# A change to a kernel

A Trainium2 kernel in raw Bass. Each change is traced through the code before it is run; then its result is given, and at the end why.

## The inputs

From the reference program:

~~~python
kernel_name = 'mk_xattn_seq_d1_seqx_r4_5ea32c'
_drawn_inputs = setup_inputs
def setup_inputs(seed: int=0):
    np.random.seed(seed)
    _w = jnp.asarray
    def _rec_inputs():
        import jax
        import jax.numpy as jnp
        _rk = jax.random.key(seed)
        x = -0.000125 + 0.9999 * jax.random.normal(jax.random.fold_in(_rk, 1), (32, 128, 1024), jnp.float32)
        _lenS = 128 - jax.random.randint(jax.random.fold_in(_rk, 7), (32,), 0, max(1, 128 // 4) + 1, jnp.int32)
        _lenS2 = 128 - jax.random.randint(jax.random.fold_in(_rk, 8), (32,), 0, max(1, 128 // 4) + 1, jnp.int32)
        _ctx_4096P = jax.random.normal(jax.random.fold_in(_rk, 11), (32, 16, 1024), jnp.float32)
        _ctx_4096c = jax.random.dirichlet(jax.random.fold_in(_rk, 511), 0.3 * jnp.ones((16,), jnp.float32), (32, 128))
        _ctx_4096t = jnp.einsum('bsk,bkd->bsd', _ctx_4096c, _ctx_4096P)
        _ctx_4096t = _ctx_4096t * jax.lax.rsqrt(jnp.mean(jnp.square(_ctx_4096t)) + 1e-12) * 0.953939
        ctx_4096 = -1.52775e-05 + 0.999936 * (_ctx_4096t + 0.3 * jax.random.normal(jax.random.fold_in(_rk, 611), (32, 128, 1024), jnp.float32))
        return (x, ctx_4096)
    x, ctx_4096 = _rec_inputs()
    def _L0_xattn_setup():
        import jax, jax.numpy as jnp
        import numpy as np
        NUM_HEADS = 8
        EPS = 1e-05
        def _conv1x1(W, b, t):
            return jnp.einsum('oc,bcl->bol', W, t) + b[None, :, None]
        key = jax.random.key(seed)
        ks = jax.random.split(key, 12)
        B, C, E, L = (16, 128, 128, 1024)
        s = lambda k, shape, sc=1.0: jax.random.normal(k, shape, dtype=jnp.float32) * sc
        return {'x': s(ks[0], (B, E, L)), 'y': s(ks[1], (B, C, L)), 'Wq': s(ks[2], (E, C), 0.02), 'bq': jnp.zeros((E,), jnp.float32), 'Wk': s(ks[3], (E, C), 0.02), 'bk': jnp.zeros((E,), jnp.float32), 'Wv': s(ks[4], (E, E), 0.02), 'bv': jnp.zeros((E,), jnp.float32), 'Wo': s(ks[5], (E, E), 0.02), 'bo': jnp.zeros((E,), jnp.float32), 'gn_w': jnp.ones((E,), jnp.float32), 'gn_b': jnp.zeros((E,), jnp.float32)}
    _L0_xattn_all = _L0_xattn_setup()
    _L0_xattn_in = {k: v for k, v in _L0_xattn_all.items() if k in ('Wq', 'bq', 'Wk', 'bk', 'Wv', 'bv', 'Wo', 'bo', 'gn_w', 'gn_b')}
    del _L0_xattn_all
    return {'x': x, 'ctx_4096': ctx_4096, 'L0_xattn_Wq': _L0_xattn_in['Wq'], 'L0_xattn_bq': _L0_xattn_in['bq'], 'L0_xattn_Wk': _L0_xattn_in['Wk'], 'L0_xattn_bk': _L0_xattn_in['bk'], 'L0_xattn_Wv': _L0_xattn_in['Wv'], 'L0_xattn_bv': _L0_xattn_in['bv'], 'L0_xattn_Wo': _L0_xattn_in['Wo'], 'L0_xattn_bo': _L0_xattn_in['bo'], 'L0_xattn_gn_w': _L0_xattn_in['gn_w'], 'L0_xattn_gn_b': _L0_xattn_in['gn_b']}
def setup_inputs(seed=0):
    import zlib
    import numpy as np
    out = dict(_drawn_inputs(seed))
    spreads = {'L0_xattn_bq': (0.0, 0.575),
     'L0_xattn_bk': (0.0, 0.575),
     'L0_xattn_bv': (0.0, 0.678),
     'L0_xattn_bo': (0.0, 0.1),
     'L0_xattn_gn_w': (1.0, 0.2),
     'L0_xattn_gn_b': (0.0, 0.1)}
    factors = {'ctx_4096': 4.089, 'L0_xattn_Wq': 2.903, 'L0_xattn_Wk': 2.724}
    for name, (base, spread) in spreads.items():
        noise = np.random.default_rng([zlib.crc32(name.encode()), seed]).standard_normal(out[name].shape)
        drawn = base * np.exp(spread * noise) if base else spread * noise
        out[name] = jnp.asarray(drawn.astype(out[name].dtype))
    for name, factor in factors.items():
        out[name] = (out[name] * factor).astype(out[name].dtype)
    return out
~~~

## The kernel

This version passes the check below.

~~~python
from contextlib import ExitStack
import concourse.bass as bass
from concourse import mybir
ALU = mybir.AluOpType
ACT = mybir.ActivationFunctionType
F32 = mybir.dt.float32
F32R = mybir.dt.float32r
HEADS = 8
EPS = 1e-5
OFF_HEAD = 1e30
SLOTS = 4
LAGS = 5
EARLY = 2
WARM_UP = 8
FILL = 1
def xattn_groupnorm_kernel(nc, x, yT, weights, biases, columns, out):
    B, E, L = x.shape
    C = yT.shape[2]
    P = 128
    assert E == P and C == P and L % (4 * P) == 0 and B % SLOTS == 0
    DH = E // HEADS
    CH = L // P
    HALF = L // 2
    HCH = CH // 2
    HL = 2 * C + 2
    SCALE = float(E) ** -0.5
    with ExitStack() as ctx:
        def sb(name, shape, dt=F32):
            return ctx.enter_context(nc.sbuf_tensor(name, shape, dt))
        def ps(name, shape, dt=F32):
            return ctx.enter_context(nc.psum_tensor(name, shape, dt))
        def sem(name):
            return ctx.enter_context(nc.semaphore(name))
        y_sb = sb("y_sb", [P, SLOTS, CH, C])
        x_sb = sb("x_sb", [P, SLOTS, L])
        out_sb = sb("out_sb", [P, SLOTS, L])
        hl_sb = sb("hl_sb", [P, SLOTS, CH, HL], F32R)
        lsuma = sb("lsuma", [P, CH // 4, C])
        lsumb = sb("lsumb", [P, CH // 4, C])
        lsum2 = sb("lsum2", [P, CH // 4, C])
        lsum = sb("lsum", [P, 2, C], F32R)
        b2_sb = sb("b2_sb", [P, 2, C], F32R)
        g_sb = sb("g_sb", [P, 2, C])
        s_sb = sb("s_sb", [P, 2])
        high_sb = sb("high_sb", [P, EARLY])
        p_sb = sb("p_sb", [P, 2, E])
        sbk_sb = sb("sbk_sb", [P, 2, E])
        sc_sb = sb("sc_sb", [P, 2, E])
        a_sb = sb("a_sb", [P, 2, E])
        r_sb = sb("r_sb", [P, 2, E])
        m_sb = sb("m_sb", [P, 2, E + 1])
        smin = sb("smin", [P, 2])
        zsum = sb("zsum", [P, 2])
        zinv = sb("zinv", [P, 2])
        bn = sb("bn", [P, 2, 2, 6])
        mv = sb("mv", [P, 2, 2])
        colsum = sb("colsum", [P, 2])
        st_in = sb("st_in", [P, 2, 3])
        cp = sb("cp", [P, 2])
        nvar = sb("nvar", [P, 2])
        veps = sb("veps", [P, 2])
        rstd = sb("rstd", [P, 2])
        wshift = sb("wshift", [P, 2])
        gain = sb("gain", [P, 3])
        shift = sb("shift", [P, 3])
        w_in = sb("w_in", [P, 4, P])
        wkT, woT, wv = w_in[:, 1, :], w_in[:, 2, :], w_in[:, 3, :]
        wqT = sb("wqT", [P, P])
        ident = sb("ident", [P, P + 1])
        ident_r = sb("ident_r", [P, P], F32R)
        onesn = sb("onesn", [P, P])
        ones_r = sb("ones_r", [P, 2], F32R)
        mask = sb("mask", [P, HEADS, DH])
        diag = sb("diag", [P, 2, E])
        bqB = sb("bqB", [P, E])
        bkB = sb("bkB", [P, E])
        bq_col = sb("bq_col", [P, 1])
        k0 = sb("k0", [P, E])
        cols = sb("cols", [P, 6])
        bq_raw, bk_raw, bv, bo, gn_w, gn_b = cols[:, 0:1], cols[:, 1:2], cols[:, 2:3], cols[:, 3:4], cols[:, 4:5], cols[:, 5:6]
        nhalf = sb("nhalf", [P, 1])
        warm = sb("warm", [P, 1])
        g_ps = ps("g_ps", [P, 512])
        ps_ps = ps("ps_ps", [P, 4, P])
        rm_ps = ps("rm_ps", [P, 512])
        st_ps = ps("st_ps", [P, 512])
        o_ps = ps("o_ps", [P, 2, L])
        row_ps = rm_ps[:, 0:2 * E].rearrange("p (v e) -> p v e", v=2)
        p_ps, sc_ps, r_ps, m_ps = ps_ps[:, 0, :], ps_ps[:, 1, :], rm_ps[:, 0:P], rm_ps[:, 256:256 + E + 1]
        s_ps = g_ps[:, 2 * C:2 * C + 1]
        early_ps = st_ps[:, 4:4 + 2 * EARLY]
        o_last = [g_ps[:, :], ps_ps[:, :, :].rearrange("p a b -> p (a b)")]
        y_in = [sem(f"y_in{k}") for k in range(SLOTS)]
        x_in = [sem(f"x_in{k}") for k in range(SLOTS)]
        out_done = [sem(f"out_done{k}") for k in range(SLOTS)]
        w_loaded = sem("w_loaded")
        c_loaded = sem("c_loaded")
        const_pool = sem("const_pool")
        const_dve = sem("const_dve")
        rows_ready = sem("rows_ready")
        bq_copied = sem("bq_copied")
        bk_copied = sem("bk_copied")
        wq_scaled = sem("wq_scaled")
        k0_ready = sem("k0_ready")
        h_ready = sem("h_ready")
        l_ready = sem("l_ready")
        lsuma_ready = sem("lsuma_ready")
        lsumb_ready = sem("lsumb_ready")
        lsum2_ready = sem("lsum2_ready")
        lsum_ready = sem("lsum_ready")
        hl_ready = sem("hl_ready")
        b2_copied = sem("b2_copied")
        g_ready = sem("g_ready")
        g_copied = sem("g_copied")
        s_copied = sem("s_copied")
        high_copied = sem("high_copied")
        low_ready = sem("low_ready")
        p_ready = sem("p_ready")
        p_copied = sem("p_copied")
        sbk_ready = sem("sbk_ready")
        sc_ready = sem("sc_ready")
        smin_ready = sem("smin_ready")
        exp_done = sem("exp_done")
        zinv_ready = sem("zinv_ready")
        a_ready = sem("a_ready")
        r_ready = sem("r_ready")
        r_copied = sem("r_copied")
        m_ready = sem("m_ready")
        m_copied = sem("m_copied")
        o_ready = sem("o_ready")
        bn_done = sem("bn_done")
        mv_ready = sem("mv_ready")
        pivot_ready = sem("pivot_ready")
        dev_ready = sem("dev_ready")
        q_ready = sem("q_ready")
        st_ready = sem("st_ready")
        nvar_ready = sem("nvar_ready")
        veps_ready = sem("veps_ready")
        rstd_ready = sem("rstd_ready")
        wshift_ready = sem("wshift_ready")
        affine_ready = sem("affine_ready")
        affine_dve = sem("affine_dve")
        normed = sem("normed")
        normed_dve = sem("normed_dve")
        LAST = B - 1
        def live(b):
            return 0 <= b < B
        def loads(b):
            return 16 * (b // SLOTS + 1)
        def batch(dram, b):
            return dram[bass.ds(b, 1)].rearrange("a p l -> p (a l)")
        def half_of(half):
            return slice(half * HALF, (half + 1) * HALF)
        def o_half(b, half):
            return o_last[half] if b == LAST else o_ps[:, b % 2, half_of(half)]
        block = ctx.enter_context(nc.Block())
        @block.sync
        def _(sp):
            def load_y(b):
                if not live(b):
                    return
                if b >= SLOTS:
                    sp.wait_ge(l_ready, 2 * (b - SLOTS + 1))
                sp.dma_start(y_sb[:, b % SLOTS, :, :].rearrange("p j c -> p (j c)"),
                             yT[bass.ds(b, 1)].rearrange("a (p j) c -> p (a j c)", p=P)).then_inc(y_in[b % SLOTS], 16)
            def load_x(b):
                if not live(b):
                    return
                if b >= SLOTS:
                    sp.wait_ge(o_ready, 2 * (b - SLOTS + 1))
                sp.dma_start(x_sb[:, b % SLOTS, :], batch(x, b)).then_inc(x_in[b % SLOTS], 16)
            def store(b):
                if not live(b):
                    return
                if b == LAST:
                    sp.wait_ge(normed_dve, 1)
                    sp.dma_start(batch(out, b)[:, half_of(1)], out_sb[:, b % SLOTS, half_of(1)]).then_inc(out_done[b % SLOTS], 16)
                    return
                sp.wait_ge(normed, b + 1)
                sp.dma_start(batch(out, b), out_sb[:, b % SLOTS, :]).then_inc(out_done[b % SLOTS], 16)
            for b in range(SLOTS):
                load_y(b)
            for t in range(B + LAGS):
                if t >= 1:
                    load_y(t + SLOTS - 1)
                load_x(t)
                store(t - 5)
            for k in range(SLOTS):
                sp.wait_ge(out_done[k], 16 * (B // SLOTS + (k == LAST % SLOTS)))
        @block.gpsimd
        def _(pool):
            nc.gpsimd.memset(nhalf[:, :], -0.5).then_inc(const_pool, 1)
            nc.gpsimd.memset(ident[:, 0:P], 0.0).then_inc(const_pool, 1)
            nc.gpsimd.memset(mask[:, :, :], 0.0).then_inc(const_pool, 1)
            pool.wait_ge(const_pool, 3)
            nc.gpsimd.affine_select(out=ident[:, 0:P], in_=ident[:, 0:P], compare_op=ALU.not_equal, fill=1.0,
                                    base=0, pattern=[[-1, P]], channel_multiplier=1).then_inc(const_pool, 1)
            nc.gpsimd.affine_select(out=mask[:, :, :], in_=mask[:, :, :], compare_op=ALU.is_ge, fill=OFF_HEAD,
                                    base=0, pattern=[[-DH, HEADS], [0, DH]], channel_multiplier=1).then_inc(const_pool, 1)
            pool.wait_ge(const_pool, 5)
            nc.gpsimd.affine_select(out=mask[:, :, :], in_=mask[:, :, :], compare_op=ALU.is_ge, fill=OFF_HEAD,
                                    base=DH - 1, pattern=[[DH, HEADS], [0, DH]], channel_multiplier=-1).then_inc(const_pool, 1)
            def low(b, half):
                return hl_sb[:, b % SLOTS, half * HCH:(half + 1) * HCH, C:2 * C].bitcast(F32)
            def fold_first(b):
                if not EARLY <= b < B:
                    return
                n = b - EARLY
                pool.wait_ge(l_ready, 2 * b + 1)
                if n >= 1:
                    pool.wait_ge(lsum2_ready, n)
                part = low(b, 0)
                nc.gpsimd.tensor_tensor(lsuma[:, :, :], part[:, 0:HCH // 2, :], part[:, HCH // 2:HCH, :],
                                        ALU.add).then_inc(lsuma_ready, 1)
            def fold_second(b):
                if not EARLY <= b < B:
                    return
                n = b - EARLY
                pool.wait_ge(l_ready, 2 * b + 2)
                if n >= 1:
                    pool.wait_ge(lsum2_ready, n)
                part = low(b, 1)
                nc.gpsimd.tensor_tensor(lsumb[:, :, :], part[:, 0:HCH // 2, :], part[:, HCH // 2:HCH, :],
                                        ALU.add).then_inc(lsumb_ready, 1)
            def fold_sum(b):
                if not EARLY <= b < B:
                    return
                n = b - EARLY
                pool.wait_ge(lsuma_ready, n + 1)
                pool.wait_ge(lsumb_ready, n + 1)
                if n >= 1:
                    pool.wait_ge(lsum_ready, n)
                nc.gpsimd.tensor_tensor(lsum2[:, :, :], lsuma[:, :, :], lsumb[:, :, :], ALU.add).then_inc(lsum2_ready, 1)
            def fold_last(b):
                if not EARLY <= b < B:
                    return
                n = b - EARLY
                pool.wait_ge(lsum2_ready, n + 1)
                if n >= 2:
                    pool.wait_ge(g_ready, b - 1)
                nc.gpsimd.tensor_tensor(lsum[:, b % 2, :], lsum2[:, 0, :], lsum2[:, 1, :], ALU.add).then_inc(lsum_ready, 1)
            def inverse_deviation(b):
                if not live(b):
                    return
                pool.wait_ge(veps_ready, b + 1)
                if b >= 2:
                    pool.wait_ge(affine_ready, b - 1)
                nc.gpsimd.tensor_tensor(rstd[:, b % 2:b % 2 + 1], veps[:, b % 2:b % 2 + 1], nhalf[:, :], ALU.pow).then_inc(rstd_ready, 1)
            fold_second(2)
            fold_first(2)
            fold_sum(2)
            fold_last(2)
            fold_first(3)
            for t in range(4, B + LAGS):
                inverse_deviation(t - 5)
                fold_second(t - 1)
                fold_sum(t - 1)
                fold_last(t - 1)
                fold_first(t)
        @block.scalar
        def _(act):
            act.wait_ge(const_pool, 1)
            nc.scalar.activation(warm[:, :], nhalf[:, :], ACT.Exp)
            act.dma_start(cols[:, :], columns).then_inc(c_loaded, 16)
            act.dma_start(w_in[:, :, :].rearrange("p w c -> p (w c)"), weights).then_inc(w_loaded, 16)
            def round_half(b, half):
                if not live(b):
                    return
                if half == 0:
                    act.wait_ge(y_in[b % SLOTS], loads(b))
                    if b >= SLOTS:
                        act.wait_ge(g_ready, b - SLOTS + 1)
                chunks = slice(half * HCH, (half + 1) * HCH)
                nc.scalar.copy(hl_sb[:, b % SLOTS, chunks, 0:C], y_sb[:, b % SLOTS, chunks, :]).then_inc(h_ready, 1)
            def bias_rows():
                act.wait_ge(rows_ready, 1)
                nc.scalar.copy(bqB[:, :], row_ps[:, 0, :]).then_inc(bq_copied, 1)
                nc.scalar.copy(bkB[:, :], row_ps[:, 1, :]).then_inc(bk_copied, 1)
            def copy_cross(b):
                if not live(b):
                    return
                act.wait_ge(hl_ready, b + 1)
                if b >= 2:
                    act.wait_ge(g_copied, b - 1)
                nc.scalar.copy(b2_sb[:, b % 2, :], g_ps[:, C:2 * C]).then_inc(b2_copied, 1)
            def scale_bk(b):
                if not live(b):
                    return
                if b == 0:
                    act.wait_ge(bk_copied, 1)
                act.wait_ge(s_copied, b + 1)
                if b >= 2:
                    act.wait_ge(sc_ready, b - 1)
                nc.scalar.mul(sbk_sb[:, b % 2, :], bkB[:, :], s_sb[:, b % 2:b % 2 + 1]).then_inc(sbk_ready, 1)
            def exponential(b):
                if not live(b):
                    return
                act.wait_ge(smin_ready, b + 1)
                if b >= 2:
                    act.wait_ge(r_ready, b - 1)
                nc.scalar.activation(a_sb[:, b % 2, :], sc_sb[:, b % 2, :], ACT.Exp, bias=smin[:, b % 2:b % 2 + 1], scale=-1.0,
                                     accum_out=zsum[:, b % 2:b % 2 + 1]).then_inc(exp_done, 1)
            def normalise(b):
                if not live(b):
                    return
                act.wait_ge(zinv_ready, b + 1)
                nc.scalar.mul(a_sb[:, b % 2, :], a_sb[:, b % 2, :], zinv[:, b % 2:b % 2 + 1]).then_inc(a_ready, 1)
            def copy_r(b):
                if not live(b):
                    return
                act.wait_ge(r_ready, b + 1)
                if b >= 2:
                    act.wait_ge(m_ready, b - 1)
                nc.scalar.copy(r_sb[:, b % 2, :], r_ps).then_inc(r_copied, 1)
            def gain_and_shift(b):
                if not 0 <= b < LAST:
                    return
                if b == 0:
                    act.wait_ge(c_loaded, 16)
                act.wait_ge(rstd_ready, b + 1)
                nc.scalar.mul(gain[:, b % 2:b % 2 + 1], gn_w, rstd[:, b % 2:b % 2 + 1])
                act.wait_ge(wshift_ready, b + 1)
                nc.scalar.activation(shift[:, b % 2:b % 2 + 1], wshift[:, b % 2:b % 2 + 1], ACT.Identity,
                                     bias=gn_b, scale=rstd[:, b % 2:b % 2 + 1]).then_inc(affine_ready, 1)
            def output(b):
                if not live(b):
                    return
                if b >= SLOTS:
                    act.wait_ge(out_done[b % SLOTS], loads(b - SLOTS))
                if b == LAST:
                    act.wait_ge(affine_dve, 1)
                    nc.scalar.activation(out_sb[:, b % SLOTS, half_of(0)], o_half(b, 0), ACT.Identity,
                                         bias=shift[:, 2:3], scale=gain[:, 2:3]).then_inc(normed, 1)
                    act.wait_ge(normed, B)
                    act.dma_start(batch(out, b)[:, half_of(0)], out_sb[:, b % SLOTS, half_of(0)]).then_inc(out_done[b % SLOTS], 16)
                    return
                act.wait_ge(affine_ready, b + 1)
                nc.scalar.activation(out_sb[:, b % SLOTS, :], o_ps[:, b % 2, :], ACT.Identity,
                                     bias=shift[:, b % 2:b % 2 + 1], scale=gain[:, b % 2:b % 2 + 1]).then_inc(normed, 1)
            round_half(0, 0)
            round_half(0, 1)
            bias_rows()
            round_half(1, 0)
            copy_cross(0)
            round_half(1, 1)
            round_half(2, 0)
            round_half(2, 1)
            scale_bk(0)
            round_half(3, 0)
            copy_cross(1)
            round_half(3, 1)
            exponential(0)
            normalise(0)
            scale_bk(1)
            copy_r(0)
            copy_cross(2)
            for t in range(4, B):
                exponential(t - 3)
                normalise(t - 3)
                gain_and_shift(t - 5)
                scale_bk(t - 2)
                copy_r(t - 3)
                round_half(t, 0)
                output(t - 5)
                copy_cross(t - 1)
                round_half(t, 1)
            b = LAST
            exponential(b - 2)
            normalise(b - 2)
            scale_bk(b - 1)
            gain_and_shift(b - 4)
            copy_r(b - 2)
            output(b - 4)
            exponential(b - 1)
            copy_cross(b)
            normalise(b - 1)
            scale_bk(b)
            copy_r(b - 1)
            gain_and_shift(b - 3)
            output(b - 3)
            exponential(b)
            normalise(b)
            copy_r(b)
            gain_and_shift(b - 2)
            output(b - 2)
            gain_and_shift(b - 1)
            output(b - 1)
            output(b)
        @block.vector
        def _(dve):
            nc.vector.memset(onesn[:, :], -1.0 / E).then_inc(const_dve, 1)
            nc.vector.memset(ones_r[:, :].bitcast(F32), 1.0).then_inc(const_dve, 1)
            nc.vector.memset(hl_sb[:, :, :, 2 * C:HL].bitcast(F32), 1.0).then_inc(const_dve, 1)
            dve.wait_ge(const_pool, 6)
            nc.vector.tensor_copy(ident_r[:, :], ident[:, 0:P]).then_inc(const_dve, 1)
            dve.wait_ge(c_loaded, 16)
            nc.vector.tensor_scalar(diag[:, 0, :], ident[:, 0:P], bq_raw, SCALE * E, ALU.mult, ALU.mult).then_inc(const_dve, 1)
            nc.vector.tensor_scalar(diag[:, 1, :], ident[:, 0:P], bk_raw, -float(E), ALU.mult, ALU.mult).then_inc(const_dve, 1)
            nc.vector.tensor_scalar(bq_col[:, :], bq_raw, -SCALE * L, None, ALU.mult).then_inc(const_dve, 1)
            def rest_half(b, half):
                if not live(b):
                    return
                chunks = slice(half * HCH, (half + 1) * HCH)
                dve.wait_ge(h_ready, 2 * b + 1 + half)
                nc.vector.tensor_tensor(hl_sb[:, b % SLOTS, chunks, C:2 * C], y_sb[:, b % SLOTS, chunks, :],
                                        hl_sb[:, b % SLOTS, chunks, 0:C].bitcast(F32), ALU.subtract).then_inc(l_ready, 1)
            def scale_wq():
                dve.wait_ge(w_loaded, 16)
                nc.vector.tensor_scalar(wqT[:, :], w_in[:, 0, :], -SCALE, None, ALU.mult).then_inc(wq_scaled, 1)
            def mask_and_bias():
                dve.wait_ge(bk_copied, 1)
                dve.wait_ge(const_dve, 7)
                nc.vector.scalar_tensor_tensor(out=k0[:, :], in0=bkB[:, :], scalar=bq_col[:, :],
                                               in1=mask[:, :, :].rearrange("p h d -> p (h d)"),
                                               op0=ALU.mult, op1=ALU.add).then_inc(k0_ready, 1)
            def add_gram(b):
                if not live(b):
                    return
                dve.wait_ge(g_ready, b + 1)
                if b >= 2:
                    dve.wait_ge(p_ready, b - 1)
                nc.vector.tensor_tensor(g_sb[:, b % 2, :], g_ps[:, 0:C], b2_sb[:, b % 2, :].bitcast(F32), ALU.add).then_inc(g_copied, 1)
            def copy_sum(b):
                if not live(b):
                    return
                dve.wait_ge(g_ready, b + 1)
                if b >= 2:
                    dve.wait_ge(sbk_ready, b - 1)
                if b < EARLY:
                    dve.wait_ge(high_copied, b + 1)
                    dve.wait_ge(low_ready, b + 1)
                    nc.vector.tensor_tensor(s_sb[:, b % 2:b % 2 + 1], early_ps[:, 2 * b:2 * b + 1], high_sb[:, b:b + 1],
                                            ALU.add).then_inc(s_copied, 1)
                else:
                    nc.vector.tensor_copy(s_sb[:, b % 2:b % 2 + 1], s_ps).then_inc(s_copied, 1)
            def copy_high_sum(b):
                dve.wait_ge(g_ready, b + 1)
                nc.vector.tensor_copy(high_sb[:, b:b + 1], s_ps).then_inc(high_copied, 1)
            def add_query_bias(b):
                if not live(b):
                    return
                if b == 0:
                    dve.wait_ge(bq_copied, 1)
                dve.wait_ge(s_copied, b + 1)
                dve.wait_ge(p_ready, b + 1)
                if b >= 2:
                    dve.wait_ge(sc_ready, b - 1)
                nc.vector.scalar_tensor_tensor(out=p_sb[:, b % 2, :], in0=bqB[:, :], scalar=s_sb[:, b % 2:b % 2 + 1],
                                               in1=p_ps, op0=ALU.mult, op1=ALU.add).then_inc(p_copied, 1)
            def minimum(b):
                if not live(b):
                    return
                if b == 0:
                    dve.wait_ge(k0_ready, 1)
                if b >= 2:
                    dve.wait_ge(exp_done, b - 1)
                dve.wait_ge(sc_ready, b + 1)
                nc.vector.tensor_tensor_reduce(out=sc_sb[:, b % 2, :], in0=sc_ps, in1=k0[:, :], scale=1.0,
                                               scalar=3e38, op0=ALU.add, op1=ALU.min,
                                               accum_out=smin[:, b % 2:b % 2 + 1]).then_inc(smin_ready, 1)
            def invert_sum(b):
                if not live(b):
                    return
                dve.wait_ge(exp_done, b + 1)
                nc.vector.reciprocal(zinv[:, b % 2:b % 2 + 1], zsum[:, b % 2:b % 2 + 1]).then_inc(zinv_ready, 1)
            def fold_matrix(b):
                if not live(b):
                    return
                dve.wait_ge(m_ready, b + 1)
                nc.vector.tensor_tensor_reduce(out=m_sb[:, b % 2, 0:E], in0=m_ps[:, 0:E], in1=ident[:, 0:P], scale=1.0,
                                               scalar=0.0, op0=ALU.add, op1=ALU.add, accum_out=colsum[:, b % 2:b % 2 + 1])
                nc.vector.tensor_tensor(m_sb[:, b % 2, E:E + 1], m_ps[:, E:E + 1], bo, ALU.add).then_inc(m_copied, 1)
            def pivot_column(b):
                if not live(b):
                    return
                dve.wait_ge(x_in[b % SLOTS], loads(b))
                dve.wait_ge(m_copied, b + 1)
                nc.vector.scalar_tensor_tensor(out=st_in[:, (b + 1) % 2, 2:3], in0=colsum[:, b % 2:b % 2 + 1],
                                               scalar=x_sb[:, b % SLOTS, 0:1], in1=m_sb[:, b % 2, E:E + 1],
                                               op0=ALU.mult, op1=ALU.add).then_inc(pivot_ready, 1)
            def statistics_of(b, half):
                if not live(b):
                    return
                dve.wait_ge(o_ready, 2 * b + 1 + half)
                nc.vector.bn_stats(bn[:, b % 2, half, :], o_half(b, half)).then_inc(bn_done, 1)
            def aggregate(b):
                if not live(b):
                    return
                dve.wait_ge(bn_done, 2 * b + 2)
                nc.vector.bn_aggr(mv[:, b % 2, :], bn[:, b % 2, :, :].rearrange("p a b -> p (a b)")).then_inc(mv_ready, 1)
            def deviation(b):
                if not live(b):
                    return
                dve.wait_ge(mv_ready, b + 1)
                nc.vector.tensor_tensor(st_in[:, b % 2, 0:1], mv[:, b % 2, 0:1], cp[:, b % 2:b % 2 + 1], ALU.add).then_inc(dev_ready, 1)
            def square(b):
                if not live(b):
                    return
                dve.wait_ge(dev_ready, b + 1)
                nc.vector.tensor_scalar(st_in[:, b % 2, 1:2], st_in[:, b % 2, 0:1], st_in[:, b % 2, 0:1], mv[:, b % 2, 1:2],
                                        ALU.mult, ALU.add).then_inc(q_ready, 1)
            def negative_variance(b):
                if not live(b):
                    return
                dve.wait_ge(st_ready, b + 2)
                nc.vector.tensor_scalar(nvar[:, b % 2:b % 2 + 1], st_ps[:, 0:1], st_ps[:, 0:1], st_ps[:, 1:2],
                                        ALU.mult, ALU.add).then_inc(nvar_ready, 1)
            def shift_by_pivot(b):
                if not live(b):
                    return
                dve.wait_ge(st_ready, b + 1)
                nc.vector.tensor_tensor(cp[:, b % 2:b % 2 + 1], m_sb[:, b % 2, E:E + 1], st_ps[:, 2:3], ALU.add)
            def weighted_shift(b):
                if not live(b):
                    return
                if b >= 2:
                    dve.wait_ge(affine_ready, b - 1)
                dve.wait_ge(st_ready, b + 2)
                nc.vector.scalar_tensor_tensor(out=wshift[:, b % 2:b % 2 + 1], in0=st_ps[:, 0:1], scalar=cp[:, b % 2:b % 2 + 1],
                                               in1=gn_w, op0=ALU.add, op1=ALU.mult).then_inc(wshift_ready, 1)
            def variance(b):
                if not live(b):
                    return
                if b >= LAST - 3:
                    dve.wait_ge(rstd_ready, b - 1)
                dve.wait_ge(nvar_ready, b + 1)
                nc.vector.tensor_scalar(veps[:, b % 2:b % 2 + 1], nvar[:, b % 2:b % 2 + 1], -1.0, EPS,
                                        ALU.mult, ALU.add).then_inc(veps_ready, 1)
            def last_output():
                h = LAST % 2
                dve.wait_ge(rstd_ready, B)
                nc.vector.tensor_tensor(gain[:, 2:3], gn_w, rstd[:, h:h + 1], ALU.mult)
                dve.wait_ge(wshift_ready, B)
                nc.vector.scalar_tensor_tensor(out=shift[:, 2:3], in0=wshift[:, h:h + 1], scalar=rstd[:, h:h + 1],
                                               in1=gn_b, op0=ALU.mult, op1=ALU.add).then_inc(affine_dve, 1)
                dve.wait_ge(out_done[LAST % SLOTS], loads(LAST - SLOTS))
                dve.wait_ge(affine_dve, 1)
                nc.vector.tensor_scalar(out_sb[:, LAST % SLOTS, half_of(1)], o_half(LAST, 1), gain[:, 2:3],
                                        shift[:, 2:3], ALU.mult, ALU.add).then_inc(normed_dve, 1)
            rest_half(0, 0)
            rest_half(0, 1)
            scale_wq()
            mask_and_bias()
            rest_half(1, 0)
            add_gram(0)
            copy_high_sum(0)
            rest_half(1, 1)
            copy_sum(0)
            add_query_bias(0)
            rest_half(2, 0)
            rest_half(2, 1)
            minimum(0)
            add_gram(1)
            copy_high_sum(1)
            invert_sum(0)
            copy_sum(1)
            add_query_bias(1)
            rest_half(3, 0)
            rest_half(3, 1)
            fold_matrix(0)
            pivot_column(0)
            minimum(1)
            shift_by_pivot(0)
            add_gram(2)
            invert_sum(1)
            for t in range(4, B):
                copy_sum(t - 2)
                if t > 4:
                    rest_half(t - 1, 1)
                statistics_of(t - 4, 0)
                statistics_of(t - 4, 1)
                add_query_bias(t - 2)
                aggregate(t - 4)
                deviation(t - 4)
                fold_matrix(t - 3)
                square(t - 4)
                pivot_column(t - 3)
                rest_half(t, 0)
                minimum(t - 2)
                negative_variance(t - 4)
                shift_by_pivot(t - 3)
                weighted_shift(t - 4)
                variance(t - 4)
                add_gram(t - 1)
                invert_sum(t - 2)
            b = LAST
            copy_sum(b - 1)
            statistics_of(b - 3, 0)
            rest_half(b, 1)
            add_query_bias(b - 1)
            statistics_of(b - 3, 1)
            aggregate(b - 3)
            fold_matrix(b - 2)
            minimum(b - 1)
            deviation(b - 3)
            pivot_column(b - 2)
            square(b - 3)
            invert_sum(b - 1)
            negative_variance(b - 3)
            variance(b - 3)
            copy_sum(b)
            weighted_shift(b - 3)
            add_gram(b)
            statistics_of(b - 2, 0)
            add_query_bias(b)
            fold_matrix(b - 1)
            statistics_of(b - 2, 1)
            minimum(b)
            shift_by_pivot(b - 2)
            pivot_column(b - 1)
            invert_sum(b)
            aggregate(b - 2)
            statistics_of(b - 1, 0)
            deviation(b - 2)
            square(b - 2)
            statistics_of(b - 1, 1)
            negative_variance(b - 2)
            variance(b - 2)
            fold_matrix(b)
            shift_by_pivot(b - 1)
            aggregate(b - 1)
            pivot_column(b)
            deviation(b - 1)
            weighted_shift(b - 2)
            square(b - 1)
            statistics_of(b, 0)
            negative_variance(b - 1)
            shift_by_pivot(b)
            weighted_shift(b - 1)
            variance(b - 1)
            statistics_of(b, 1)
            aggregate(b)
            deviation(b)
            square(b)
            negative_variance(b)
            variance(b)
            weighted_shift(b)
            last_output()
        @block.tensor
        def _(pe):
            def product(dst, lhsT, rhs, start=True, stop=True, **more):
                return nc.tensor.matmul(dst, lhsT, rhs, start=start, stop=stop, **more)
            def keep_busy(count):
                for _ in range(count):
                    product(o_ps[:, 1, 0:P], onesn[:, :], onesn[:, :])
            def gram(b, half):
                if not live(b):
                    return
                pe.wait_ge(l_ready, 2 * b + 1 + half)
                if half == 0 and b >= 1:
                    pe.wait_ge(g_copied, b)
                    if b <= EARLY:
                        pe.wait_ge(high_copied, b)
                    else:
                        pe.wait_ge(s_copied, b)
                for c in range(half * HCH, (half + 1) * HCH):
                    mm = product(g_ps[:, 0:HL], hl_sb[:, b % SLOTS, c, 0:C], hl_sb[:, b % SLOTS, c, :],
                                 start=(c == 0), stop=(c == CH - 1))
                if half == 1:
                    mm.then_inc(hl_ready, 1)
            def transpose_cross(b):
                if not live(b):
                    return
                pe.wait_ge(b2_copied, b + 1)
                transposed = product(g_ps[:, 0:C], b2_sb[:, b % 2, :], ident_r[:, :], start=False, skip_group_check=True)
                if b < EARLY:
                    transposed.then_inc(g_ready, 1)
                else:
                    pe.wait_ge(lsum_ready, b - EARLY + 1)
                    product(g_ps[:, 2 * C:HL], lsum[:, b % 2, :], ones_r[:, :], start=False,
                            skip_group_check=True).then_inc(g_ready, 1)
            def low_sum(b, chunks):
                if b >= 1:
                    pe.wait_ge(s_copied, b)
                for c in chunks:
                    low = product(early_ps[:, 2 * b:2 * b + 2], hl_sb[:, b, c, C:2 * C], ones_r[:, :],
                                  start=(c == 0), stop=(c == CH - 1))
                if CH - 1 in chunks:
                    low.then_inc(low_ready, 1)
            def query(b):
                if not live(b):
                    return
                if b == 0:
                    pe.wait_ge(wq_scaled, 1)
                pe.wait_ge(g_copied, b + 1)
                if b >= 1:
                    pe.wait_ge(smin_ready, b)
                product(p_ps, g_sb[:, b % 2, :], wqT[:, :]).then_inc(p_ready, 1)
            def scores(b):
                if not live(b):
                    return
                pe.wait_ge(p_copied, b + 1)
                pe.wait_ge(sbk_ready, b + 1)
                product(sc_ps, p_sb[:, b % 2, :], wkT, stop=False)
                product(sc_ps, wqT[:, :], sbk_sb[:, b % 2, :], start=False).then_inc(sc_ready, 1)
            def softmax_product(b):
                if not live(b):
                    return
                pe.wait_ge(a_ready, b + 1)
                if b >= 1:
                    pe.wait_ge(m_copied, b)
                product(r_ps, a_sb[:, b % 2, :], woT).then_inc(r_ready, 1)
            def value_product(b):
                if not live(b):
                    return
                pe.wait_ge(r_copied, b + 1)
                product(m_ps[:, 0:E], wv, r_sb[:, b % 2, :])
                product(m_ps[:, E:E + 1], r_sb[:, b % 2, :], bv).then_inc(m_ready, 1)
            def input_product(b, half):
                if not live(b):
                    return
                if half == 0:
                    pe.wait_ge(m_copied, b + 1)
                    pe.wait_ge(x_in[b % SLOTS], loads(b))
                    if 2 <= b < LAST:
                        pe.wait_ge(normed, b - 1)
                product(o_half(b, half), m_sb[:, b % 2, 0:E], x_sb[:, b % SLOTS, half_of(half)]).then_inc(o_ready, 1)
            def statistics(b):
                if live(b):
                    pe.wait_ge(q_ready, b + 1)
                if live(b + 1):
                    pe.wait_ge(pivot_ready, b + 2)
                if live(b) or live(b + 1):
                    part = slice(0 if live(b) else 2, 3 if live(b + 1) else 2)
                    product(st_ps[:, part], onesn[:, :], st_in[:, b % 2, part]).then_inc(st_ready, 1)
            pe.wait_ge(const_dve, 1)
            keep_busy(WARM_UP)
            pe.wait_ge(const_dve, 6)
            product(row_ps[:, :, :].rearrange("p v e -> p (v e)"), onesn[:, :],
                    diag[:, :, :].rearrange("p v e -> p (v e)")).then_inc(rows_ready, 1)
            gram(0, 0)
            gram(0, 1)
            low_sum(0, range(0, HCH))
            transpose_cross(0)
            low_sum(0, range(HCH, CH))
            keep_busy(FILL)
            query(0)
            gram(1, 0)
            gram(1, 1)
            scores(0)
            transpose_cross(1)
            low_sum(1, range(0, CH))
            query(1)
            gram(2, 0)
            softmax_product(0)
            gram(2, 1)
            value_product(0)
            scores(1)
            transpose_cross(2)
            statistics(-1)
            for t in range(4, B):
                input_product(t - 4, 0)
                input_product(t - 4, 1)
                softmax_product(t - 3)
                query(t - 2)
                gram(t - 1, 0)
                value_product(t - 3)
                gram(t - 1, 1)
                scores(t - 2)
                statistics(t - 4)
                transpose_cross(t - 1)
            b = LAST
            input_product(b - 3, 0)
            query(b - 1)
            input_product(b - 3, 1)
            softmax_product(b - 2)
            gram(b, 0)
            value_product(b - 2)
            scores(b - 1)
            gram(b, 1)
            input_product(b - 2, 0)
            statistics(b - 3)
            transpose_cross(b)
            softmax_product(b - 1)
            input_product(b - 2, 1)
            query(b)
            value_product(b - 1)
            scores(b)
            input_product(b - 1, 0)
            input_product(b - 1, 1)
            softmax_product(b)
            statistics(b - 2)
            value_product(b)
            input_product(b, 0)
            statistics(b - 1)
            input_product(b, 1)
            statistics(b)
_INS = ['x', 'ctx', 'weights', 'biases', 'columns']
_OUTS = [((32, 128, 1024), 'float32')]
def kernel(x, ctx_4096, L0_xattn_Wq, L0_xattn_bq, L0_xattn_Wk, L0_xattn_bk, L0_xattn_Wv, L0_xattn_bv,
           L0_xattn_Wo, L0_xattn_bo, L0_xattn_gn_w, L0_xattn_gn_b):
    import numpy as _np
    import concourse.bacc as _bacc
    from concourse import mybir as _mybir
    from concourse.bass_utils import run_bass_kernel_spmd as _run
    Wq, Wk, Wv, Wo = (_np.asarray(w) for w in (L0_xattn_Wq, L0_xattn_Wk, L0_xattn_Wv, L0_xattn_Wo))
    laid_out = {
        "x": _np.asarray(x),
        "ctx": _np.swapaxes(_np.asarray(ctx_4096), 1, 2),
        "weights": _np.concatenate([Wq.T, Wk.T, Wo.T, Wv], axis=1),
        "biases": _np.stack([_np.asarray(v) for v in (L0_xattn_bq, L0_xattn_bk)]),
        "columns": _np.stack([_np.asarray(v) for v in (L0_xattn_bq, L0_xattn_bk, L0_xattn_bv, L0_xattn_bo,
                                                       L0_xattn_gn_w, L0_xattn_gn_b)], axis=1),
    }
    nc = _bacc.Bacc("TRN2", target_bir_lowering=False, num_devices=1)
    arrays, args = {}, []
    for name in _INS:
        a = _np.ascontiguousarray(laid_out[name])
        arrays[f"in_{name}_dram"] = a
        args.append(nc.dram_tensor(f"in_{name}_dram", a.shape, _mybir.dt.from_np(a.dtype), kind="ExternalInput").ap())
    for i, (shape, dtype) in enumerate(_OUTS):
        dt = _mybir.dt.from_np(_np.dtype(dtype))
        args.append(nc.dram_tensor(f"out_{i}_dram", shape, dt, kind="ExternalOutput").ap())
    xattn_groupnorm_kernel(nc, *args)
    r = _run(nc, [arrays], core_ids=[0])
    got = tuple(r.results[0][f"out_{i}_dram"] for i in range(len(_OUTS)))
    return got[0]
~~~

## The check

Each version is built for the chip and then run in the instruction-level simulator with its race detector on. The run must end, and the outputs must be finite and agree with the reference within bounds. A version can fail by a data race, a semaphore race, a deadlock, NaN or inf, wrong values, a read of memory that it has not written, or a refusal by the build. The simulator fills memory that was never written with NaN and refuses most reads of bytes that still belong to an earlier tile. The race detector takes semaphore waits and drains, with what follows from them, as order. Queue order serves between TensorE's matmuls and transposes, except in the row-tile case below; on another engine it does not order a compute instruction's write after an earlier compute instruction's read, whatever the distance. It also counts as data races, when nothing orders them, two engines on one PSUM bank and 32-partition quadrant, reads included; two matmuls from different row tiles of one tiling mode into one bank and quadrant; and two Pool instructions in which different Q7 cores both read or both write the same 16 partitions, the cores being counted from each operand's start partition. A wait on an engine's compute instruction covers its earlier compute instructions. Most reads of SBUF or PSUM bytes last written under another tensor's name are refused, padding included.

## Change 1, to the kernel above

~~~diff
--- before.py
+++ after.py
@@ -138,6 +138,7 @@
         veps_ready = sem("veps_ready")
         rstd_ready = sem("rstd_ready")
         wshift_ready = sem("wshift_ready")
+        gain_ready = sem("gain_ready")
         affine_ready = sem("affine_ready")
         affine_dve = sem("affine_dve")
         normed = sem("normed")
@@ -312,16 +313,20 @@
                 if b >= 2:
                     act.wait_ge(m_ready, b - 1)
                 nc.scalar.copy(r_sb[:, b % 2, :], r_ps).then_inc(r_copied, 1)
-            def gain_and_shift(b):
+            def write_gain(b):
                 if not 0 <= b < LAST:
                     return
                 if b == 0:
                     act.wait_ge(c_loaded, 16)
                 act.wait_ge(rstd_ready, b + 1)
-                nc.scalar.mul(gain[:, b % 2:b % 2 + 1], gn_w, rstd[:, b % 2:b % 2 + 1])
+                nc.scalar.mul(gain[:, b % 2:b % 2 + 1], gn_w, rstd[:, b % 2:b % 2 + 1]).then_inc(gain_ready, 1)
+            def write_shift(b):
+                if not 0 <= b < LAST:
+                    return
                 act.wait_ge(wshift_ready, b + 1)
+                act.wait_ge(gain_ready, b + 1)
                 nc.scalar.activation(shift[:, b % 2:b % 2 + 1], wshift[:, b % 2:b % 2 + 1], ACT.Identity,
-                                     bias=gn_b, scale=rstd[:, b % 2:b % 2 + 1]).then_inc(affine_ready, 1)
+                                     bias=gn_b, scale=gain[:, b % 2:b % 2 + 1]).then_inc(affine_ready, 1)
             def output(b):
                 if not live(b):
                     return
@@ -354,21 +359,24 @@
             scale_bk(1)
             copy_r(0)
             copy_cross(2)
+            round_half(4, 0)
             for t in range(4, B):
                 exponential(t - 3)
+                round_half(t, 1)
                 normalise(t - 3)
-                gain_and_shift(t - 5)
+                write_gain(t - 5)
                 scale_bk(t - 2)
                 copy_r(t - 3)
-                round_half(t, 0)
+                write_shift(t - 5)
                 output(t - 5)
                 copy_cross(t - 1)
-                round_half(t, 1)
+                round_half(t + 1, 0)
             b = LAST
             exponential(b - 2)
             normalise(b - 2)
             scale_bk(b - 1)
-            gain_and_shift(b - 4)
+            write_gain(b - 4)
+            write_shift(b - 4)
             copy_r(b - 2)
             output(b - 4)
             exponential(b - 1)
@@ -376,14 +384,17 @@
             normalise(b - 1)
             scale_bk(b)
             copy_r(b - 1)
-            gain_and_shift(b - 3)
+            write_gain(b - 3)
+            write_shift(b - 3)
             output(b - 3)
             exponential(b)
             normalise(b)
             copy_r(b)
-            gain_and_shift(b - 2)
+            write_gain(b - 2)
+            write_shift(b - 2)
             output(b - 2)
-            gain_and_shift(b - 1)
+            write_gain(b - 1)
+            write_shift(b - 1)
             output(b - 1)
             output(b)
         @block.vector
@@ -417,13 +428,10 @@
                 if not live(b):
                     return
                 dve.wait_ge(g_ready, b + 1)
-                if b >= 2:
-                    dve.wait_ge(p_ready, b - 1)
                 nc.vector.tensor_tensor(g_sb[:, b % 2, :], g_ps[:, 0:C], b2_sb[:, b % 2, :].bitcast(F32), ALU.add).then_inc(g_copied, 1)
             def copy_sum(b):
                 if not live(b):
                     return
-                dve.wait_ge(g_ready, b + 1)
                 if b >= 2:
                     dve.wait_ge(sbk_ready, b - 1)
                 if b < EARLY:
@@ -443,8 +451,6 @@
                     dve.wait_ge(bq_copied, 1)
                 dve.wait_ge(s_copied, b + 1)
                 dve.wait_ge(p_ready, b + 1)
-                if b >= 2:
-                    dve.wait_ge(sc_ready, b - 1)
                 nc.vector.scalar_tensor_tensor(out=p_sb[:, b % 2, :], in0=bqB[:, :], scalar=s_sb[:, b % 2:b % 2 + 1],
                                                in1=p_ps, op0=ALU.mult, op1=ALU.add).then_inc(p_copied, 1)
             def minimum(b):
@@ -452,8 +458,6 @@
                     return
                 if b == 0:
                     dve.wait_ge(k0_ready, 1)
-                if b >= 2:
-                    dve.wait_ge(exp_done, b - 1)
                 dve.wait_ge(sc_ready, b + 1)
                 nc.vector.tensor_tensor_reduce(out=sc_sb[:, b % 2, :], in0=sc_ps, in1=k0[:, :], scale=1.0,
                                                scalar=3e38, op0=ALU.add, op1=ALU.min,
@@ -469,11 +473,11 @@
                 dve.wait_ge(m_ready, b + 1)
                 nc.vector.tensor_tensor_reduce(out=m_sb[:, b % 2, 0:E], in0=m_ps[:, 0:E], in1=ident[:, 0:P], scale=1.0,
                                                scalar=0.0, op0=ALU.add, op1=ALU.add, accum_out=colsum[:, b % 2:b % 2 + 1])
+                dve.wait_ge(x_in[b % SLOTS], loads(b))
                 nc.vector.tensor_tensor(m_sb[:, b % 2, E:E + 1], m_ps[:, E:E + 1], bo, ALU.add).then_inc(m_copied, 1)
             def pivot_column(b):
                 if not live(b):
                     return
-                dve.wait_ge(x_in[b % SLOTS], loads(b))
                 dve.wait_ge(m_copied, b + 1)
                 nc.vector.scalar_tensor_tensor(out=st_in[:, (b + 1) % 2, 2:3], in0=colsum[:, b % 2:b % 2 + 1],
                                                scalar=x_sb[:, b % SLOTS, 0:1], in1=m_sb[:, b % 2, E:E + 1],
@@ -497,8 +501,9 @@
                 if not live(b):
                     return
                 dve.wait_ge(dev_ready, b + 1)
-                nc.vector.tensor_scalar(st_in[:, b % 2, 1:2], st_in[:, b % 2, 0:1], st_in[:, b % 2, 0:1], mv[:, b % 2, 1:2],
-                                        ALU.mult, ALU.add).then_inc(q_ready, 1)
+                nc.vector.scalar_tensor_tensor(out=st_in[:, b % 2, 1:2], in0=st_in[:, b % 2, 0:1],
+                                               scalar=st_in[:, b % 2, 0:1], in1=mv[:, b % 2, 1:2],
+                                               op0=ALU.mult, op1=ALU.add).then_inc(q_ready, 1)
             def negative_variance(b):
                 if not live(b):
                     return
@@ -515,9 +520,11 @@
                     return
                 if b >= 2:
                     dve.wait_ge(affine_ready, b - 1)
-                dve.wait_ge(st_ready, b + 2)
-                nc.vector.scalar_tensor_tensor(out=wshift[:, b % 2:b % 2 + 1], in0=st_ps[:, 0:1], scalar=cp[:, b % 2:b % 2 + 1],
-                                               in1=gn_w, op0=ALU.add, op1=ALU.mult).then_inc(wshift_ready, 1)
+                if b == LAST:
+                    nc.vector.scalar_tensor_tensor(out=wshift[:, b % 2:b % 2 + 1], in0=st_ps[:, 0:1], scalar=cp[:, b % 2:b % 2 + 1],
+                                                   in1=gn_w, op0=ALU.add, op1=ALU.mult).then_inc(wshift_ready, 1)
+                    return
+                nc.vector.tensor_tensor(wshift[:, b % 2:b % 2 + 1], st_ps[:, 0:1], cp[:, b % 2:b % 2 + 1], ALU.add).then_inc(wshift_ready, 1)
             def variance(b):
                 if not live(b):
                     return
@@ -566,6 +573,7 @@
             for t in range(4, B):
                 copy_sum(t - 2)
                 if t > 4:
+                    invert_sum(t - 3)
                     rest_half(t - 1, 1)
                 statistics_of(t - 4, 0)
                 statistics_of(t - 4, 1)
@@ -582,9 +590,9 @@
                 weighted_shift(t - 4)
                 variance(t - 4)
                 add_gram(t - 1)
-                invert_sum(t - 2)
             b = LAST
             copy_sum(b - 1)
+            invert_sum(b - 2)
             statistics_of(b - 3, 0)
             rest_half(b, 1)
             add_query_bias(b - 1)
@@ -710,8 +718,9 @@
                 if not live(b):
                     return
                 if half == 0:
-                    pe.wait_ge(m_copied, b + 1)
-                    pe.wait_ge(x_in[b % SLOTS], loads(b))
+                    if b >= LAST - 2:
+                        pe.wait_ge(m_copied, b + 1)
+                        pe.wait_ge(x_in[b % SLOTS], loads(b))
                     if 2 <= b < LAST:
                         pe.wait_ge(normed, b - 1)
                 product(o_half(b, half), m_sb[:, b % 2, 0:E], x_sb[:, b % SLOTS, half_of(half)]).then_inc(o_ready, 1)
~~~

### Trace

1. Inventory, in diff order.
 - Semaphore `gain_ready` is added.
 - ACT: `gain_and_shift` splits into `write_gain`/`write_shift`; the shift's scale becomes `gain` instead of `rstd`.
 - ACT order: `round_half(4, 0)` goes into the prologue; in the loop `round_half(t, 1)` moves up and `round_half(t + 1, 0)` ends the trip. The tail calls are split.
 - DVE: `add_gram` loses `p_ready`; `copy_sum` loses `g_ready`; `add_query_bias` loses `sc_ready`; `minimum` loses `exp_done`.
 - DVE: the `x_in` wait moves from `pivot_column` into `fold_matrix`; `square` becomes `scalar_tensor_tensor`; `weighted_shift` loses `st_ready` and, except for LAST, the `gn_w` factor.
 - DVE order: `invert_sum` moves to the next trip's start.
 - PE: `input_product` waits on `m_copied` and `x_in` only from b = 29 (LAST = 31).

2. Does the split affine keep its value? Before: `wshift = (st0 + cp) * gn_w`, shift = wshift * rstd + gn_b. Now wshift = st0 + cp and the scale is gain = gn_w * rstd, the same product. LAST keeps the old form, and `last_output` multiplies by `rstd`, so that agrees too. `write_shift` waits `gain_ready` b+1 before it reads the gain, which closes the same-engine read after write.

3. Are gain, rstd and wshift overwritten too soon? `write_gain(b)` waits `rstd_ready` b+1, which descends from veps, st, q, bn and `o_ready` of b, and `input_product(b)` waited `normed` b-1; so `output(b-2)` has read its gain. Pool rewrites rstd after `affine_ready` b-1, and that shift waited on the gain. `weighted_shift` keeps `affine_ready` b-1. These are ordered.

4. Does the moved rounding deadlock? `round_half(4, 0)` needs `y_in[0]` at 32 and `g_ready` 1; `load_y(4)` needs `l_ready` 2, from `rest_half(0, *)`. At t=10, `round_half(11, 0)` needs `g_ready` 8, produced by `transpose_cross(7)` at t=8. At t=31, `round_half(32, 0)` returns through `live`. `normalise(t-3)` needs `invert_sum(t-3)`, now near the top of DVE trip t after `copy_sum(t-2)`, whose `sbk_ready` t-3 comes from ACT trip t-2. No cycle appears. At t=4 `invert_sum(1)` is in the prologue; in the tail `invert_sum(b - 2)` precedes the work that needs it.

5. `add_gram(b)` without `p_ready`: it still waits `g_ready` b+1. On PE `query(b-1)` precedes `transpose_cross(b)` in every trip (`query(t-2)`, then `transpose_cross(t-1)`), also in prologue and tail. The PE wait therefore covers the old reads of `g_sb`.

6. `add_query_bias(b)` without `sc_ready`: `p_ready` b+1 comes from `query(b)`, which follows `scores(b-2)` on PE. For b=31, `scores(b - 1)` also precedes `query(b)`. That covers the earlier reads of `p_sb`.

7. `minimum(b)` without `exp_done`: `sc_ready` b+1 comes from `scores(b)`, which waited `sbk_ready` b+1. `scale_bk(b)` follows `exponential(b-2)` on ACT, in the loop (`exponential(t-3)`, then `scale_bk(t-2)`) and in the tail. The reuse of `sc_sb` and `smin` is covered.

8. `input_product(b, 0)` without its waits, b up to 28: at t it follows `statistics(t-5)`, which waited `pivot_ready` t-3. `pivot_column(t-4)` waited `m_copied` t-3, and `fold_matrix` now waits `x_in` before that increment. At t=4, `statistics(-1)` waited `pivot_ready` 1. For b=28, `statistics(27)` at t=31 waited 29. Both operands are safe.

9. `square`: in0, scalar and in1 are SBUF from partition 0; d*d + var is unchanged, and `dev_ready` stands. `weighted_shift(b)` without `st_ready` always follows `negative_variance(b)`, which waits `st_ready` b+2. Its new `tensor_tensor` has one PSUM input, within the limit the Trainium skill's PSUM page gives for VectorE.

10. `copy_sum(b)` without `g_ready` b+1: which earlier DVE wait supplies it? In the prologue, `add_gram(0)` and `add_gram(1)` precede the matching `copy_sum`. In the loop, `add_gram(t-1)` ends trip t and `copy_sum(t-2)` opens the next: `add_gram(2)` then `copy_sum(2)` at t=4, `add_gram(14)` then `copy_sum(14)` at t=16, `add_gram(30)` then the tail's `copy_sum(b - 1)` = 30. All are covered.

11. The last one differs. The tail reads `copy_sum(b)`, `weighted_shift(b - 3)`, `add_gram(b)`. So `copy_sum(31)` precedes `add_gram(31)`, the only remaining waiter on `g_ready` 32. Its own wait is `sbk_ready` 30.

12. Can another earlier DVE wait imply `g_ready` 32? The latest are `negative_variance(28)` on `st_ready` 30, `invert_sum(30)` on `exp_done` 31 and `variance(28)` on `rstd_ready` 27. PE's tail is `scores(b - 1)`, `gram(b, 1)`, `input_product(b - 2, 0)`, `statistics(b - 3)`, `transpose_cross(b)`. `st_ready` 30 is the increment of `statistics(28)`, so gram(31) is finished, but `transpose_cross(31)` comes after it. `exp_done` 31 comes from `exponential(b - 1)`, which ACT issues just before `copy_cross(b)`. Nothing reaches past `transpose_cross(31)`.

13. What then meets? `copy_sum(31)` reads `s_ps` = `g_ps[:, 256:257]`. `transpose_cross(31)` writes `g_ps[:, 0:C]` and accumulates the `lsum` product into `g_ps[:, 2 * C:HL]`, the same column. It waits on `b2_copied` 32 and `lsum_ready` 30, neither tied to `copy_sum(31)`. So neither side is ordered. ACT's `copy_cross(31)` also reads columns 128 to 255 of that bank while DVE reads column 256; the Trainium skill's PSUM page counts reads by two engines on one bank and quadrant as a collision. If it ran early, the sum would lack the low part, a small error that the race precedes.

14. Weighing: every other removed wait is implied by another line. The missing order on `copy_sum(31)` exists on every schedule and needs no unlucky timing to be seen by a detector that follows semaphores. No deadlock or NaN precedes it. The forecast is a data race on the `g_ps` bank in the tail.

Verdict before the run: it fails with a data race (chance of passing: 4 in 100).

### Result

The version failed with a data race.

~~~text
PsumBankConflict: PSUM bank conflict (core 0): DVE READ(g_ps) and the earlier PE WRITE(g_ps) both use PSUM bank 0, partitions 0-31, and nothing orders them: the earlier instruction is PE instruction #616 and engine DVE is only synchronized with PE instructions through #614.
Prior Instruction I-3950 :  PE Matmult wait:S[lsum_ready]>=30 out=[dt.float32@g_ps_set+256:[[512, 128], [1, 2]]] in=[dt.float32r@ones_r_set:[[2, 128], [1, 2]], dt.float32r@lsum_set+128:[[256, 128], [1, 128]]] start_tensor_calc=False stop_tensor_calc=True tile_size=(128, 128) tile_position=(0, 0)  update:S[g_ready]++1
Current Instruction I-2752 : DVE TensorCopy wait:S[sbk_ready]>=30 out=[dt.float32@s_sb_set+1:[[2, 128], [1, 1]]] in=[dt.float32@g_ps_set+256:[[512, 128], [1, 1]]]  update:S[s_copied]++1
Prior Instruction Traceback:
  File
~~~

## Trying a fix

Steps 11 to 13 found this fault. The TensorCopy waiting sbk_ready>=30 is copy_sum(31), reading g_ps column 256; PE #616, waiting lsum_ready>=30, is the lsum product of transpose_cross(31). Synchronization through #614 stops short. The repair must supply g_ready 32 before that copy; a guarded wait keeps the tail order.

~~~diff
--- before.py
+++ after.py
@@ -433,4 +433,6 @@
                 if not live(b):
                     return
+                if b == LAST:
+                    dve.wait_ge(g_ready, b + 1)
                 if b >= 2:
                     dve.wait_ge(sbk_ready, b - 1)
~~~

Waiting for g_ready 32 puts copy_sum(31) after both matmuls of transpose_cross(31), and after the copy_cross(31) read that those matmuls waited for. Every earlier copy_sum follows its own add_gram, so the other removals stand. The unpatched kernel waited for this count at the same place, and neither PE nor ACT needs copy_sum(31) to produce it, so a deadlock is unlikely. The main risk is a later tail race that the first message hid. Chance of passing: 92 in 100.

The patched version passed the check.

The run confirms that the guarded wait removes the race and adds no deadlock; the patched version was not run on a chip. It cures the fault. It gives up the removal for batch 31 alone, so `copy_sum(31)` and the DVE work behind it again wait for `transpose_cross(31)`. The same wait could stand in the tail, before `copy_sum(b)`. "The unpatched kernel waited" holds for the kernel before change 1; the failing version had no such wait.

## Why change 1 failed

The deciding rule is that two engines on one PSUM bank and quadrant need an order between them, reads included. It comes from the check and from the Trainium skill's PSUM page. Before the change, the wait inside `copy_sum` protected the tail, which had the same order of calls.

By that page an overlap on a chip raises `PSUM_COLLISION` and can return wrong data; a read before the write would also miss the low part of the sum. Whether the timing overlaps on a chip was not run.

The trace in hindsight. The forecast was right. Steps 11 to 13 decided it, and they hold. The pass of the patched version settles, for the checker, the removed waits that steps 5 to 9 closed, and step 10's for the batches before 31, since the patch leaves those removed.

To carry over. When a wait is dropped because an earlier instruction on the same engine already makes it, compare the order in every unrolled prologue and tail with the loop's. Here the tail placed the reader before that instruction.
